# A change to a kernel

A Trainium2 kernel in raw Bass. Each change is traced through the code before it is run; then its result is given, and at the end why.

## The inputs

From the reference program:

~~~python
kernel_name = 'mk_prb_d1_jaxref_r2_1632b0'
~~~

The reference program's inputs, by name, type and shape:

~~~text
L0_attn_x: float32 [8, 1024, 512]
L0_attn_wq: float32 [512, 16, 32]
L0_attn_wk: float32 [512, 16, 32]
L0_attn_wv: float32 [512, 16, 32]
L0_attn_wo: float32 [512, 512]
L0_attn_omega: float32 [128, 32]
L0_attn_ln1_g: float32 [512]
L0_attn_ln1_b: float32 [512]
L0_attn_w1: float32 [512, 2048]
L0_attn_b1: float32 [2048]
L0_attn_w2: float32 [2048, 512]
L0_attn_b2: float32 [512]
L0_attn_ln2_g: float32 [512]
L0_attn_ln2_b: float32 [512]
L0_ffn_W_r: float32 [512, 512]
L0_ffn_W_k: float32 [512, 512]
L0_ffn_W_v: float32 [512, 512]
L0_ffn_mu_r: float32 [512]
L0_ffn_mu_k: float32 [512]
~~~

## The kernel

This version passes the check below. Parts that the changes do not touch are left out, as marked.

~~~python
import concourse.bass as bass
from concourse import mybir
from collections import namedtuple
from contextlib import ExitStack, nullcontext
FP32 = mybir.dt.float32
FP32R = mybir.dt.float32r
ALU = mybir.AluOpType
ACT = mybir.ActivationFunctionType
AX = mybir.AxisListType
P = 128
D = 512
H = 16
KD = D // H
M = 128
FF = 2048
NC = D // P
HC = P // KD
FC = FF // P
KW = KD + 2
TG = 2
GT = TG * P
W = D
KB = 1024
SBUF_START, SBUF_END = 16512, 229344
ATTEND = (("wk_hi", 8192), ("wk_lo", 8192), ("wr_hi", 8192), ("wr_lo", 8192), ("mix0_hi", 4096), ("mix0_lo", 4096),
# ... lines 26 to 33 left out
ATTEND_LATE = (("sq", 128), ("top", 128), ("below", 128), ("den", 128), ("rden", 128), ("mask", 32), ("n1_stats", 64),
               ("n1_mv", 32), ("n1_base", 32), ("n1_negmean", 32), ("n1_power", 32), ("n1_rstd", 32), ("n1_shift", 32),
               ("gain", 2048), ("offset", 2048), ("y_turned", 4096))
FFN_ALONE = (("hid0", 2048), ("hid1", 2048), ("bias2", 2048), ("gain2", 2048), ("offset2", 2048), ("bias1", 64),
             ("n2_stats", 64), ("n2_base", 32), ("n2_negmean", 32), ("n2_power", 32), ("n2_rstd", 32), ("n2_shift", 32))
FFN_LATE = (("t3_2_lo", 1024), ("t3_3_hi", 1024), ("t3_3_lo", 1024), ("t3_4_hi", 1024),
            ("t3_4_lo", 1024), ("t3_5_hi", 1024), ("t3_5_lo", 1024), ("t3_6_hi", 1024), ("t3_6_lo", 1024),
            ("t3_7_lo", 1024), ("hs", 2048))
FFN_OVER = (("wa0_hi", "wk_hi", 0), ("wa0_lo", "wk_hi", 4096), ("wb0_hi", "wk_hi", 8192), ("wb0_lo", "wk_hi", 12288),
# ... lines 43 to 58 left out
KEYS_OVER = (("wk_hi", "wk_hi", 0), ("wk_lo", "wk_lo", 0), ("wq_hi", "wr_hi", 0), ("wq_lo", "wr_lo", 0),
# ... lines 60 to 67 left out
SHARED = (("wk_hi", (P, NC, D), FP32R), ("wk_lo", (P, NC, D), FP32R), ("wr_hi", (P, NC, D), FP32R),
# ... lines 69 to 75 left out
KEYS_LATE = (("z_sum", 8192), ("z_all", 8192), ("kv_out", 2176), ("fold_rows", 128), ("z_turned", 2048), ("z_rows", 256), ("floor", 512), ("om4", 512),
             ("sq", 128), ("top", 128), ("below", 128), ("n0_stats", 64), ("n0_mv", 32), ("n0_base", 32),
             ("n0_negmean", 32), ("n0_power", 32), ("n0_rstd", 32), ("n0_shift", 32))
USCALE = float(KD) ** -0.25
FLOOR = 1e-6 * float(M) ** 0.5
EPS0, EPS1 = 1e-5, 1e-6
TERMS = ((0, 0), (0, 1), (1, 0))
class Scope:
    def __init__(self, nc, name, places=None, shared=()):
        self.nc, self.name, self.places, self.shared, self.sems = nc, name, places, shared, []
    def sbuf_tensor(self, name, shape, dt):
        if name in self.shared:
            return nullcontext(self.shared[name])
        if self.places is None:
            return self.nc.sbuf_tensor(self.name + name, shape, dt)
        return nullcontext(self.nc.alloc_sbuf_tensor_at(self.name + name, shape, dt, offset=self.places[name]))
    def psum_tensor(self, name, shape, dt):
        return self.nc.psum_tensor(self.name + name, shape, dt)
    def sem(self, name):
        self.sems.append(self.nc.alloc_semaphore(self.name + name))
        return self.sems[-1]
def end_of(nc, *scopes):
    nc.all_engine_barrier()
    nc.clear_and_free_semaphores([s for scope in scopes for s in scope.sems])
    nc.all_engine_barrier()
Early = namedtuple("Early", "scope q_loaded x_loaded mu_loaded carried diff_ready mix_full mix_hi mix_ready sums_stored k_full0 k_full1")
Programs = namedtuple("Programs", "sync gpsimd scalar vector tensor scope")
def lay_out(at, *tensors):
    places = {}
    for name, size in tensors:
        places[name] = at
        at += size
    assert at <= SBUF_END
    return places, at
def tile_of(cols, t):
    return cols.rearrange("p (n t) -> p t n", t=TG)[:, t]
def load_turned(sp, dst, src, loaded):
    for b in range(HC):
        sp.dma_start(dst[b * KD:(b + 1) * KD, :, :].rearrange("p c (a n) -> p c a n", a=HC),
                     src.rearrange("(a i) (c b) n -> b i c a n", a=HC, b=HC)[b]).then_inc(loaded, 16)
class Bank:
    def __init__(self, mem, ctx, name):
        self.t = ctx.enter_context(mem.psum_tensor(name, [P, W], FP32))
        self.full = mem.sem(name + "_full")
        self.free = mem.sem(name + "_free")
BankAt = namedtuple("BankAt", "t")
class Pair:
    def __init__(self, mem, ctx, name, shape):
        self.hi = ctx.enter_context(mem.sbuf_tensor(name + "_hi", shape, FP32R))
        self.lo = ctx.enter_context(mem.sbuf_tensor(name + "_lo", shape, FP32R))
    def __getitem__(self, key):
        return (self.hi[key], self.lo[key])
def f32(ap):
    return ap.bitcast(FP32)
def wait(eng, sem, value):
    if isinstance(value, int) and value <= 0:
        return
    eng.wait_ge(sem, value)
def wait_alone(eng, sem, value, passed):
    wait(eng, sem, value)
    eng.sem_inc(passed, 1)
def product(pe, out, stationary, moving, start, stop):
    for n, (a, b) in enumerate(TERMS):
        last = pe.matmul(out, stationary[a], moving[b], start=start and n == 0,
                         stop=stop and n == len(TERMS) - 1)
    return last
def halves(bank):
    return bank.t[:, :].rearrange("p (a n) -> p a n", a=2)
def by_half(bank):
    return bank[:, :].rearrange("p (a n) -> p a n", a=2)
def by_head(bank):
    return bank[:, :].rearrange("p (h k) -> p h k", h=H)
def by_group(dram):
    return dram.rearrange("(g t p) d -> g p t d", t=TG, p=P)
def by_pairs(dram):
    return dram.rearrange("(g p t) d -> g p t d", t=TG, p=P)
def row_on_all(vector, n):
    return vector.rearrange("(a n) -> a n", a=1).broadcast_to([P, n])
def make_identity(pool, ident, made):
    pool.memset(ident[:, :], 0.0).then_inc(made, 1)
    pool.wait_ge(made, 1)
    pool.affine_select(out=ident[:, :], in_=ident[:, :], compare_op=ALU.not_equal, fill=1.0, base=0,
                       pattern=[[-1, P]], channel_multiplier=1).then_inc(made, 1)
def split_weights(mem, ctx, name, weights, stages, banks=(), ident=None):
    loaded = [mem.sem(f"{name}_loaded{s}") for s in range(len(stages))]
# ... lines 161 to 165 left out
    for n, (_, dst, turned) in enumerate(weights):
# ... lines 167 to 176 left out
    def load(sp, part=every):
        for n in part:
            src = weights[n][0]
            if n >= ns:
                sp.wait_ge(done, through[n - ns])
            sp.dma_start(stages[n % ns], src).then_inc(loaded[n % ns], 16)
    def turn(pe, at):
        for k, (n, _, _, fill, m) in enumerate(steps):
            if k not in at:
                continue
            pe.wait_ge(loaded[n % ns], 16 * (n // ns + 1))
            if fill >= len(banks):
                pe.wait_ge(done, k - len(banks) + 1)
            for c in range(NC):
                last = pe.transpose(banks[fill % len(banks)].t[:, c * P:(c + 1) * P],
                                    stages[n % ns][:, m, c * P:(c + 1) * P], ident[:, :])
            last.then_inc(turned_full, 1)
    def hi(act, part=every, at=range(len(steps))):
        for k, (n, src, dst, fill, _) in enumerate(steps):
            if n not in part or k not in at:
                continue
            if fill is None:
                act.wait_ge(loaded[n % ns], 16 * (n // ns + 1))
            else:
                act.wait_ge(turned_full, fill + 1)
            act.activation(dst[0], src, ACT.Copy).then_inc(rounded, 1)
    def lo(dve, part=every, at=range(len(steps))):
        for k, (n, src, dst, _, _) in enumerate(steps):
            if n not in part or k not in at:
                continue
            dve.wait_ge(rounded, k + 1)
            dve.tensor_tensor(dst[1], src, f32(dst[0]), ALU.subtract).then_inc(done, 1)
    return load, turn, hi, lo, done, through
class Norm:
    def __init__(self, mem, ctx, name, eps):
        def sb(n, shape):
            return ctx.enter_context(mem.sbuf_tensor(f"{name}_{n}", shape, FP32))
        self.eps = eps
        self.stats = sb("stats", [P, TG, 6])
        self.mv = sb("mv", [P, TG, 2])
        self.base = sb("base", [P, TG])
        self.negmean = sb("negmean", [P, TG])
        self.power = sb("power", [P, TG])
        self.rstd = sb("rstd", [P, TG])
        self.shift = sb("shift", [P, TG])
        self.chain = mem.sem(name + "_chain")
        self.passed = mem.sem(name + "_passed")
        self.root = mem.sem(name + "_root")
        self.ready = mem.sem(name + "_ready")
    def init(self, pool):
        pool.memset(self.power[:, :], -0.5).then_inc(self.root, 1)
    def reduce(self, dve, g, tiles):
        c, n = self.chain, 6
        for t in range(TG):
            dve.bn_stats(self.stats[:, t, :], tiles[t]).then_inc(c, 1)
        for t in range(TG):
            wait_alone(dve, c, g * n + 1 + t, self.passed)
            dve.bn_aggr(self.mv[:, t, :], self.stats[:, t, :]).then_inc(c, 1)
        dve.wait_ge(c, g * n + 4)
        dve.tensor_scalar(self.base[:, :], self.mv[:, :, 1], self.eps, None, ALU.add).then_inc(c, 1)
        dve.tensor_scalar(self.negmean[:, :], self.mv[:, :, 0], -1.0, None, ALU.mult).then_inc(c, 1)
    def invert(self, pool, g):
        pool.wait_ge(self.chain, g * 6 + 6)
        pool.wait_ge(self.root, g + 1)
        pool.tensor_tensor(self.rstd[:, :], self.base[:, :], self.power[:, :], ALU.pow).then_inc(self.root, 1)
        pool.wait_ge(self.root, g + 2)
        pool.tensor_tensor(self.shift[:, :], self.negmean[:, :], self.rstd[:, :], ALU.mult).then_inc(self.ready, 1)
PE_KEYS_END = (("keys", "k", 0, -1), ("keys", "k", 1, -1), ("keys", "kv", 0, -3), ("keys", "proj", 0, -2),
# ... lines 245 to 250 left out
DVE_KEYS_END = (("keys", "v_sum", 1, -2), ("keys", "sq_q", 0, -2), ("keys", "sq_q", 1, -2), ("keys", "turn_k", 0, -1),
# ... lines 252 to 260 left out
ACT_KEYS_END = (("keys", "k", 0, -1), ("keys", "k", 1, -1), ("keys", "exp", 0, -2), ("keys", "exp", 1, -2),
# ... lines 262 to 270 left out
POOL_KEYS_END = (("keys", "z", 0, -2), ("keys", "z", 1, -2), ("keys", "z", 2, -2), ("keys", "z", 3, -2),
                 ("keys", "z", 4, -2), ("keys", "z", 5, -2), ("keys", "z", 6, -2), ("keys", "z", 7, -2),
                 ("next", "diff", 0, 0), ("keys", "z", 0, -1), ("keys", "z", 1, -1), ("keys", "z", 2, -1),
                 ("keys", "z", 3, -1), ("next", "mix", 0, 0), ("keys", "z", 4, -1), ("keys", "z", 5, -1),
                 ("keys", "z", 6, -1), ("keys", "z", 7, -1))
SP_KEYS_END = (("next", "w", 0, 0), ("next", "w", 1, 0), ("next", "w", 2, 0), ("keys", "u", 0, -2),
               ("keys", "kt_out", 0, -1), ("keys", "kt_in", 0, -1), ("next", "w", 3, 0), ("next", "w", 4, 0),
               ("keys", "u", 0, -1), ("next", "x", 0, 0), ("next", "mu", 0, 0), ("next", "w", 5, 0),
               ("keys", "sums", 0, -2), ("next", "w", 6, 0), ("next", "q", 0, 0), ("next", "w", 7, 0),
               ("keys", "sums", 0, -1))
def keys_pass(nc, places, shared, shared_banks, early, wo, w_r, w_k, w_v, mu_r, mu_k, x, wq, wk, wv, omega, xn_d, xT_d, xt_d, kt_d, u_d, kv_d, n_batches, groups_per_batch):
    G = n_batches * groups_per_batch
    GB = groups_per_batch
    x_g, xn_g = by_pairs(x), by_pairs(xn_d)
    mem = Scope(nc, "keys_", places, {name: shared[name] for name in ("omegaT", "ident", "sq_all")})
    ctx = ExitStack()
    with ctx:
        def sb(name, shape, dt=FP32):
            return ctx.enter_context(mem.sbuf_tensor(name, shape, dt))
        def sem(name):
            return mem.sem(name)
# ... lines 292 to 296 left out
        xn = sb("xn", [P, TG, D])
        xT = [Pair(mem, ctx, f"xT{n}", [P, NC, GT]) for n in range(2)]
        xT_whole = [sb(f"xT_whole{n}", [P, NC, GT]) for n in range(2)]
        xn_turned = sb("xn_turned", [P, H, KD, TG])
        uk_turned = sb("uk_turned", [P, H, KD, TG])
# ... lines 302 to 307 left out
        kT = [sb(f"kT{n}", [P, NC, GT]) for n in range(2)]
# ... lines 309 to 327 left out
        ring = [*shared_banks, ctx.enter_context(mem.psum_tensor("ring2", [P, W], FP32))]
        sums = ctx.enter_context(mem.psum_tensor("sums", [P, W], FP32))
        feat = [Bank(mem, ctx, f"feat{j}") for j in range(HC)]
        k_bank, q_bank, v_bank = (ring[0], ring[1]), (ring[2], ring[0]), (ring[1], ring[2])
        sp_passed, pool_passed = sem("sp_passed"), sem("pool_passed")
        ident_made = sem("ident_made")
        omega_loaded, omega_turned = sem("omega_loaded"), sem("omega_turned")
        omega_ready = sem("omega_ready")
        x_loaded, xn_ready, xn_stored = sem("x_loaded"), sem("xn_ready"), sem("xn_stored")
        first_turned, x_split = sem("first_turned"), sem("x_split")
        x_turned, xt_stored, xt_loaded = sem("x_turned"), sem("xt_stored"), [sem(f"xt_loaded{n}") for n in range(2)]
        k_turned, kt_stored, k_loaded = sem("k_turned"), sem("kt_stored"), [sem(f"k_loaded{n}") for n in range(2)]
        v_added = sem("v_added")
        kv_full, kv_added = sem("kv_full"), sem("kv_added")
        k_full, k_free = [sem(f"k_full{t}") for t in range(TG)], [sem(f"k_free{t}") for t in range(TG)]
# ... lines 343 to 346 left out
        xT_stored = sem("xT_stored")
# ... lines 348 to 357 left out
        for n, src in (("k", wk), ("q", wq), ("v", wv)):
# ... lines 359 to 367 left out
        for n, src in (("k", w_k), ("r", w_r), ("v", w_v), ("o", wo)):
# ... lines 369 to 376 left out
        def matrix(n):
            return range(n * n_w // 3, (n + 1) * n_w // 3)
        def pieces(g):
            return range(NC) if g == G - 1 else range((g + 1) % GB, (g + 1) % GB + 1) if g >= GB - 1 else ()
        def pieces_before(g):
            return max(0, g - GB + 1)
        def fold_bank(g, c):
            return feat[c].t if g == G - 1 else sums
        def first_bank(n):
            return (sums, ring[2])[n]
        def rows(j):
            return slice(j * KD, (j + 1) * KD)
        PE_BODY = [("k", 0, 1), ("k", 1, 1), ("kv", 0, -1), ("proj", 0, 0), ("q", 0, 1), ("q", 1, 1), ("v", 0, 1),
                   ("proj", 1, 0), ("fold", 0, -1), ("v", 1, 1)]
        DVE_BODY = [("v_sum", 1, 0), ("sq_q", 0, 0), ("sq_q", 1, 0), ("turn_k", 0, 1), ("turn_k", 1, 1),
                    ("kv", 0, -1), ("top", 0, 0), ("sq", 0, 1), ("stats", 0, 3), ("z", 0, -1), ("split", 0, 2), ("split", 1, 2),
                    ("top", 1, 0), ("sq", 1, 1), ("v_sum", 0, 1), ("turn_q", 0, 1), ("turn_q", 1, 1), ("turn_x", 0, 3)]
        ACT_BODY = [("k", 0, 1), ("k", 1, 1), ("exp", 0, 0), ("exp", 1, 0), ("exp", 2, 0), ("exp", 3, 0),
                    ("split", 0, 2), ("split", 1, 2), ("q", 0, 1), ("q", 1, 1), ("norm", 0, 3), ("v_out", 0, 1),
                    ("fold", 0, -1), ("exp", 4, 0), ("exp", 5, 0), ("exp", 6, 0), ("exp", 7, 0), ("v_out", 1, 1)]
        POOL_BODY = [("z", 0, 0), ("z", 1, 0), ("stats", 0, 3), ("z", 2, 0), ("z", 3, 0), ("z", 4, 0), ("z", 5, 0),
                     ("z", 6, 0), ("z", 7, 0)]
        SP_BODY = [("u", 0, 0), ("xt_in", 0, 2), ("kt_out", 0, 1), ("kt_in", 0, 1), ("whole", 0, 2), ("sums", 0, -1),
                   ("x", 0, 4), ("xn", 0, 3), ("xt_out", 0, 3)]
        HEAD = [("x", 0, 0), ("stats", 0, 0), ("half", 0, 0), ("weights", 0, 0), ("norm", 0, 0), ("half", 1, 0), ("first", 0, 0), ("first", 1, 0),
                ("x", 0, 1), ("xn", 0, 0), ("turn_x", 0, 0), ("xt_out", 0, 0), ("xt_in", 0, 0), ("stats", 0, 1),
                ("weights", 1, 0), ("k", 0, 0), ("norm", 0, 1), ("xn", 0, 1), ("x", 0, 2), ("turn_x", 0, 1),
                ("weights", 2, 0), ("k", 1, 0), ("turn_k", 0, 0), ("sq", 0, 0), ("turn_k", 1, 0), ("sq", 1, 0),
                ("xt_out", 0, 1), ("xt_in", 0, 1), ("whole", 0, 0), ("kt_out", 0, 0), ("kt_in", 0, 0), ("whole", 0, 1),
                ("q", 0, 0), ("stats", 0, 2), ("q", 1, 0), ("split", 0, 1), ("split", 1, 1), ("norm", 0, 2), ("x", 0, 3),
                ("xn", 0, 2), ("v", 0, 0), ("v_out", 0, 0), ("v_sum", 0, 0), ("turn_q", 0, 0), ("turn_q", 1, 0),
                ("turn_x", 0, 2), ("xt_out", 0, 2), ("v", 1, 0), ("v_out", 1, 0)]
        def run(eng, do, order, head=HEAD):
            def body(g, b, i):
                for job, n, lead in order:
                    if isinstance(g, int) and not 0 <= g + lead < G:
                        continue
                    own_b, own_i = (i + lead) // GB, (i + lead) % GB
                    if job == "fold" and not pieces(g + lead) or job == "sums" and NC - 1 not in pieces(g + lead):
                        continue
                    do(job, n, g + lead, b + own_b if own_b else b, own_i)
            for job, n, g in head:
                do(job, n, g, 0, g)
            for g in range(G - 2):
                body(g, g // GB, g % GB)
        def last_groups(do, do_next, order):
            for where, job, n, g in order:
                if where == "next":
                    do_next(job, n)
                elif job == "fold" and not pieces(G + g) or job == "sums" and NC - 1 not in pieces(G + g):
                    continue
                else:
                    do(job, n, G + g, (G + g) // GB, (G + g) % GB)
        block = ctx.enter_context(nc.Block())
        @block.sync
        def _(sp):
            def do(job, n, g, b, i):
                if job == "x":
                    wait(sp, xn_ready, TG * g)
                    sp.dma_start(xin[:, :, :], x_g[g]).then_inc(x_loaded, 16)
                    if isinstance(g, int) and g == 0:
                        for j in range(HC):
                            sp.dma_start(om4[:, j * KD:(j + 1) * KD], omega).then_inc(omega_loaded, 16)
                        load_w(sp)
                if job == "xn":
                    sp.wait_ge(xn_ready, TG * g + TG)
                    sp.dma_start(xn_g[g], xn[:, :, :]).then_inc(xn_stored, 16)
                if job == "xt_out":
                    wait_alone(sp, x_turned, TG * g + TG, sp_passed)
                    sp.dma_start(xt_d[g], xn_turned[:, :, :, :].rearrange("p b j t -> p b (j t)")).then_inc(xt_stored, 16)
                if job == "xt_in":
                    sp.wait_ge(xt_stored, 16 * g + 16)
                    wait(sp, x_split, 2 * (g - 1))
                    if g > 1:
                        wait_alone(sp, xT_stored, 16 * (g - 1), sp_passed)
                    load_turned(sp, xT_whole[g % 2], xt_d[g], xt_loaded[g % 2])
                if job == "whole":
                    wait_alone(sp, xt_loaded[g % 2], 64 * (g // 2 + 1), sp_passed)
                    sp.dma_start(xT_d[g], xT_whole[g % 2][:, :, :]).then_inc(xT_stored, 16)
                if job == "kt_out":
                    wait_alone(sp, k_turned, TG * g + TG, sp_passed)
                    sp.dma_start(kt_d[g], uk_turned[:, :, :, :].rearrange("p b j t -> p b (j t)")).then_inc(kt_stored, 16)
                if job == "kt_in":
                    wait_alone(sp, kt_stored, 16 * g + 16, sp_passed)
                    for j in range(HC):
                        wait(sp, feat[j].full, TG * (g - 1))
                    load_turned(sp, kT[g % 2], kt_d[g], k_loaded[g % 2])
                if job == "u":
                    wait_alone(sp, u_turned, TG * g + TG, sp_passed)
                    sp.dma_start(u_d[g], uq_turned[:, :, :, :].rearrange("p b j t -> p b (j t)")).then_inc(u_stored, 16)
                if job == "sums":
                    b = (g + 1) // GB - 1
                    wait_alone(sp, fold_out, NC * b + NC, sp_passed)
                    sp.dma_start(kv_d[b], kv_out[:, :, :].rearrange("p h k -> p (h k)")).then_inc(sums_stored, 16)
            def do_next(job, n):
                if job == "mu":
                    for m, src in enumerate((mu_k, mu_r)):
                        with nc.allow_non_contiguous_dma(reason="one vector of the model width"):
                            sp.dma_start(mu_next[:, m, :], src.rearrange("(c p) -> p c", p=P)).then_inc(early.mu_loaded, 16)
                if job == "w":
                    if n == 0:
                        sp.wait_ge(xn_ready, TG * G)
                    if n == 1:
                        sp.wait_ge(x_turned, TG * G)
                        sp.wait_ge(xn_stored, 16 * G)
                    if n == 3:
                        sp.wait_ge(xT_stored, 16 * G)
                        sp.wait_ge(x_split, 2 * G)
                    load_next(sp, (n,))
                if job == "x":
                    sp.wait_ge(early.carried, 1)
                    sp.dma_start(xT_next[:, :, 1:1 + GT], xT_d[0]).then_inc(early.x_loaded, 16)
                if job == "q":
                    for j in range(HC):
# ... lines 491 to 493 left out
            run(sp, do, SP_BODY)
            last_groups(do, do_next, SP_KEYS_END)
            sp.wait_ge(xn_stored, 16 * G)
            sp.wait_ge(xt_stored, 16 * G)
            sp.wait_ge(kt_stored, 16 * G)
            sp.wait_ge(xT_stored, 16 * G)
            sp.wait_ge(u_stored, 16 * G)
        @block.gpsimd
        def _(pool):
# ... lines 503 to 529 left out
            def do_next(job, n):
                if job == "diff":
                    pool.wait_ge(early.carried, 1)
                    pool.wait_ge(early.x_loaded, 16)
                    pool.wait_ge(u_turned, TG * G)
                    pool.tensor_tensor(diff_next[:, :, :], xT_next[:, :, 1:1 + GT], xT_next[:, :, 0:GT], ALU.subtract)\
                        .then_inc(early.diff_ready, 1)
                if job == "mix":
                    pool.wait_ge(early.mix_hi, 1)
                    pool.tensor_tensor(mix_next[1][:, :, :], mixed_next[:, :, :], f32(mix_next[0][:, :, :]), ALU.subtract)\
                        .then_inc(early.mix_ready, 1)
            run(pool, do, POOL_BODY)
            last_groups(do, do_next, POOL_KEYS_END)
        @block.scalar
        def _(act):
            act.wait_ge(omega_turned, 1)
            act.activation(omT[:, :], sums[:, 0:M], ACT.Copy).then_inc(omega_ready, 1)
            def do(job, n, g, b, i):
                if job == "half":
# ... lines 549 to 551 left out
                if job == "norm":
                    act.wait_ge(norm.ready, g + 1)
                    wait(act, x_turned, TG * g)
                    wait(act, xn_stored, 16 * g)
                    if g == 1:
# ... lines 557 to 561 left out
                    act.wait_ge(first_turned, n + 1)
                    act.activation(xT[0].hi[:, 2 * n:2 * n + 2, :], by_half(first_bank(n)), ACT.Copy).then_inc(xT_hi, 1)
                if job == "split":
                    act.wait_ge(xt_loaded[g % 2], 64 * (g // 2 + 1))
                    for t in range(TG):
                        wait(act, v_full[t], g - 1)
                    act.activation(xT[g % 2].hi[:, 2 * n:2 * n + 2, :], xT_whole[g % 2][:, 2 * n:2 * n + 2, :], ACT.Copy)\
# ... lines 569 to 575 left out
                if job == "k":
                    act.wait_ge(k_full[n], g + 1)
                    wait(act, k_turned, TG * (g - 1) + n + 1)
                    wait(act, sq_ready[n], g)
                    act.activation(uk[:, n, :], k_bank[n][:, :], ACT.Copy, scale=USCALE)
# ... lines 581 to 610 left out
            def do_next(job, n):
                if job == "hi":
                    for t in range(TG):
                        act.wait_ge((k_full, q_full, v_full, v_full)[n // 4][t], G)
                    hi_next(act, at=(n,))
                if job == "mix":
                    act.wait_ge(early.mix_full, 1)
                    act.activation(mix_next[0][:, :, :], mixed_next[:, :, :], ACT.Copy).then_inc(early.mix_hi, 1)
            run(act, do, ACT_BODY)
            last_groups(do, do_next, ACT_KEYS_END)
        @block.vector
        def _(dve):
            def do(job, n, g, b, i):
# ... lines 624 to 635 left out
                    dve.tensor_tensor(xT[g % 2].lo[:, 2 * n:2 * n + 2, :], xT_whole[g % 2][:, 2 * n:2 * n + 2, :],
                                      f32(xT[g % 2].hi[:, 2 * n:2 * n + 2, :]), ALU.subtract).then_inc(x_split, 1)
                if job == "turn_x":
                    wait(dve, xt_stored, 16 * g)
                    for t in range(TG):
                        dve.wait_ge(xn_ready, TG * g + t + 1)
                        dve.transpose(xn_turned[:, :, :, t], xn[:, t, :].rearrange("p (b k) -> p b k", k=KD)).then_inc(x_turned, 1)
                if job == "turn_k":
                    dve.wait_ge(k_free[n], g + 1)
                    wait(dve, kt_stored, 16 * g)
                    dve.transpose(uk_turned[:, :, :, n], uk[:, n, :].rearrange("p (b k) -> p b k", k=KD)).then_inc(k_turned, 1)
                if job == "v_sum":
                    total = v_sum[g // GB % 2]
# ... lines 649 to 691 left out
                if job == "kv":
# ... lines 693 to 697 left out
                    if i == 0:
                        dve.tensor_copy(total, sums[:, :]).then_inc(kv_added, 1)
                    else:
                        dve.tensor_tensor(total, sums[:, :], total, ALU.add).then_inc(kv_added, 1)
            def do_next(job, n):
                if job == "first":
                    for t in range(TG):
                        dve.wait_ge(sq_ready[t], G)
                    dve.memset(xT_next[:, :, 0:1], 0.0).then_inc(early.carried, 1)
                if job == "lo":
                    lo_next(dve, at=(n,))
                if job == "mixed":
                    dve.wait_ge(early.mu_loaded, 16 * 2)
                    dve.wait_ge(early.diff_ready, 1)
                    dve.wait_ge(k_turned, TG * G)
                    for c in range(NC):
                        last_mix = dve.scalar_tensor_tensor(out=mixed_next[:, c, :], in0=diff_next[:, c, :],
                                                            scalar=mu_next[:, 0, c:c + 1], in1=xT_next[:, c, 0:GT],
                                                            op0=ALU.mult, op1=ALU.add)
                    last_mix.then_inc(early.mix_full, 1)
            run(dve, do, DVE_BODY)
            last_groups(do, do_next, DVE_KEYS_END)
        @block.tensor
        def _(pe):
            pe.wait_ge(omega_loaded, 16 * HC)
            pe.wait_ge(ident_made, 2)
            pe.transpose(sums[:, 0:P], om4[:, :], ident[:, :]).then_inc(omega_turned, 1)
            pe.wait_ge(omega_ready, 1)
            def do(job, n, g, b, i):
# ... lines 727 to 754 left out
                        last = product(pe, bank[:, :], tile, w[job][:, c, :], start=c == 0, stop=c == NC - 1)
                    last.then_inc(full, 1)
                if job == "proj":
                    pe.wait_ge(k_loaded[g % 2], 64 * (g // 2 + 1))
                    wait(pe, e_ready[1 - n], NC * g + NC if n == 1 else NC * g)
                    for c in range(NC):
                        for j in range(HC):
# ... lines 762 to 808 left out
            def do_next(job, n):
# ... lines 810 to 813 left out
                if job == "k":
                    pe.wait_ge(early.mix_ready, 1)
                    pe.wait_ge(next_split, 10 + n)
                    for a in range(2):
                        at = 2 * n + a
                        for c in range(NC):
                            last = product(pe, ring[n][:, a * GT:(a + 1) * GT],
                                           [part[:, c, at * P:(at + 1) * P] for part in w_next["k"]],
                                           [part[:, c, :] for part in mix_next], start=c == 0, stop=c == NC - 1)
                    last.then_inc((early.k_full0, early.k_full1)[n], 1)
            run(pe, do, PE_BODY)
            last_groups(do, do_next, PE_KEYS_END)
# ... lines 826 to 829 left out
def attend_pass(nc, places, shared, shared_banks, early, ln1_g, ln1_b, w2, xn_d, xT_d, u_d, kv_d, y_d, yT_d, r_d,
                den_d, rden_d, part_d, n_batches, groups_per_batch):
    G = n_batches * groups_per_batch
    GB = groups_per_batch
    S = GB * GT
# ... lines 835 to 837 left out
    with ctx:
        def sb(name, shape, dt=FP32):
            return ctx.enter_context(mem.sbuf_tensor(name, shape, dt))
        def sem(name):
            return mem.sem(name)
# ... lines 843 to 877 left out
        turn = ctx.enter_context(mem.psum_tensor("turn", [P, W], FP32))
# ... lines 879 to 882 left out
        sp_passed = sem("sp_passed")
# ... lines 884 to 906 left out
        PE_BODY = [("num", 0, -1), ("num", 1, -1), ("num", 2, -1), ("num", 3, -1), ("max", 0, 0), ("k", 0, 0),
                   ("max", 1, 0), ("k", 1, 0), ("r", 0, 0), ("below", 0, 0), ("feat", 0, 0), ("r", 1, 0), ("out", 0, 0),
                   ("feat", 1, 0), ("out", 1, 0), ("wo", 0, -1), ("wo", 1, -1)]
        DVE_BODY = [("top", 0, 0), ("top", 1, 0), ("recip", 0, -1), ("below", 0, 0), ("mix", 0, 1), ("exp", 0, 0),
                    ("o", 0, -1), ("out", 0, 0), ("turn_y", 0, -2), ("hi", 1, 0), ("out", 1, 0), ("mix", 1, 1), ("wo", 0, -1),
                    ("wo", 1, -1), ("stats", 0, -1), ("part_lo", 0, 0)]
        ACT_BODY = [("num", 0, -1), ("num", 1, -1), ("num", 2, -1), ("num", 3, -1), ("norm", 0, -2), ("k", 0, 0),
                    ("k", 1, 0), ("below", 0, 0), ("kv", 0, 0), ("r", 0, 0), ("exp", 0, 0), ("mix", 0, 1), ("r", 1, 0),
                    ("oT", 0, -1), ("exp", 1, 0), ("mix", 1, 1), ("part_hi", 0, 0)]
        POOL_BODY = [("diff", 0, 1), ("k", 0, 0), ("k", 1, 0), ("norm", 0, -2), ("mix", 0, 1), ("oT", 0, -1),
                     ("stats", 0, -1), ("mix", 1, 1),
                   ("part_sums", 0, 0)]
        SP_BODY = [("load_x", 0, 1), ("q", 0, 1), ("den_store", 0, -1), ("den_load", 0, -1), ("rden_store", 0, -1),
# ... lines 920 to 922 left out
        HEAD = [("mix", 1)]
        OF_BATCH = {"kv": 0, "part_load": 0, "part_sums": 0, "part_hi": 1, "part_lo": 2, "part_store": 3}
        def run(eng, do, order):
            def body(g, b, i):
                for job, n, lead in order:
                    if isinstance(g, int) and not 0 <= g + lead < G:
                        continue
                    if job in OF_BATCH and i != OF_BATCH[job]:
                        continue
                    do(job, n, g + lead, b, (i + lead) % GB)
            for job, n in HEAD:
                do(job, n, 0, 0, 0)
            for g in range(G - 1):
                body(g, g // GB, g % GB)
        def load_kv(sp, b):
            sp.wait_ge(early.sums_stored, 16 * b + 16)
            sp.dma_start(kv_in[:, :, :, :].rearrange("p c j k -> p (c j k)"), kv_d[b]).then_inc(kv_loaded, 16)
# ... lines 940 to 1046 left out
            def exps(cc, j, g):
                act.wait_ge(feat[j].full, 4 * g + 3 + cc)
                act.activation(feat[j].t[:, :], feat[j].t[:, :], ACT.Exp).then_inc(e_ready[j], 1)
# ... lines 1050 to 1184 left out
            def rows(j):
                return slice(j * KD, (j + 1) * KD)
# ... lines 1187 to 1272 left out
def feed_forward_pass(nc, places, left, ident, x, w1, b1, w2, b2, ln2_g, ln2_b, y_d, yT_d, r_d, part_d, out, n_groups):
    G = n_groups
    x_g, y_g, r_g, out_g = by_group(x), by_group(y_d), by_group(r_d), by_group(out)
    NH = FC // 2
    HB = 4
    NQ = 3
    Q = D // 2
    mem = Scope(nc, "ffn_", places)
    ctx = ExitStack()
    with ctx:
        def sb(name, shape, dt=FP32):
            return ctx.enter_context(mem.sbuf_tensor(name, shape, dt))
        def sem(name):
            return mem.sem(name)
# ... lines 1287 to 1307 left out
        sums = [result[0].t, hidden[2].t, hidden[3].t, result[1].t]
        sp_passed = sem("sp_passed")
# ... lines 1310 to 1330 left out
        def stage(k):
            return stages[k % len(stages)].rearrange("p (c n) -> p c n", c=pieces[k][2])
        loaded = [sem(f"w3_loaded{n}") for n in range(len(stages))]
        rounded, w_split = sem("w3_rounded"), sem("w3_split")
        ns = len(stages)
        PE_BODY = [("w1", 1, 0), ("w1", 2, 0), ("w2", 0, 0), ("w1", 3, 0), ("w2", 1, 0), ("w1", 4, 0), ("w2", 2, 0),
                   ("w1", 5, 0), ("w2", 3, 0), ("w1", 6, 0), ("w2", 4, 0), ("w1", 7, 0), ("w2", 5, 0),
                   ("w2", 6, 0), ("w1", 0, 1), ("w2", 7, 0)]
        ACT_BODY = [("w1", 1, 0), ("hs", 1, 0), ("w1", 2, 0), ("end", 0, -1), ("hs", 2, 0), ("w1", 3, 0), ("hs", 3, 0),
                    ("w1", 4, 0), ("hs", 4, 0), ("w1", 5, 0), ("hs", 5, 0), ("w1", 6, 0), ("hs", 6, 0), ("turn", 0, 1),
                    ("w1", 7, 0), ("hs", 7, 0), ("w1", 0, 1), ("hs", 0, 1)]
        DVE_BODY = [("w1", 1, 0), ("hs", 1, 0), ("stats", 0, -1), ("w1", 2, 0), ("hs", 2, 0), ("w1", 3, 0), ("hs", 3, 0),
# ... lines 1343 to 1345 left out
        POOL_BODY = [("end", 0, 0)]
        SP_BODY = [("t", 2, 0), ("t", 3, 0), ("t", 4, 0), ("end", 0, -1), ("base", 0, 0), ("t", 5, 0), ("t", 6, 0),
                   ("t", 7, 0), ("y", 0, 1), ("t", 0, 1), ("t", 1, 1)]
        def run(eng, do, order, head=()):
            for job, n, g in head:
                do(job, n, g)
            for g in range(1, G):
                for job, n, lead in order:
                    if g + lead < G:
                        do(job, n, g + lead)
        def step(g, n):
            return NH * (g - 1) + n
        def bank_use(g, n):
            return n // HB if g == 0 else NH // HB + NH // 2 * (g - 1) + n // 2
        def room(n):
            return ((left.k_full, G), (left.r_full, G), (left.r_full, G), (left.out_full, G), (left.num_full, NC * G),
                    (left.num_full, NC * G), (left.wo_full, G), (left.wo_full, G))[n]
# ... lines 1363 to 1428 left out
            def rest():
                run(sp, do, SP_BODY)
                do("end", 0, G - 1)
# ... lines 1432 to 1454 left out
            def rest():
                run(pool, do, POOL_BODY)
# ... lines 1457 to 1529 left out
            def rest():
                run(act, do, ACT_BODY, (("w1", 0, 1), ("hs", 0, 1)))
                do("end", 0, G - 1)
# ... lines 1533 to 1631 left out
            def rest():
                run(dve, do, DVE_BODY, (("w1", 0, 1), ("hs", 0, 1)))
                do("stats", 0, G - 1)
# ... lines 1635 to 1690 left out
            def rest():
                run(pe, do, PE_BODY, (("w1", 0, 1),))
            return do, rest
        return Programs(sync, gpsimd, scalar, vector, tensor, mem), y_loaded, stored
PE_CROSSING = (("attend", "num", 0, -2), ("attend", "num", 1, -2), ("attend", "num", 2, -2), ("attend", "num", 3, -2),
# ... lines 1696 to 1705 left out
DVE_CROSSING = (("attend", "top", 0, -1), ("attend", "top", 1, -1), ("attend", "recip", 0, -2),
# ... lines 1707 to 1715 left out
ACT_CROSSING = (("attend", "num", 0, -2), ("attend", "num", 1, -2), ("attend", "num", 2, -2), ("attend", "num", 3, -2),
# ... lines 1717 to 1725 left out
POOL_CROSSING = (("attend", "norm", 0, -3), ("attend", "k", 0, -1), ("attend", "k", 1, -1), ("attend", "oT", 0, -2),
                 ("attend", "stats", 0, -2), ("attend", "norm", 0, -2), ("attend", "oT", 0, -1),
                 ("ffn", "base", 0, 0), ("attend", "stats", 0, -1), ("attend", "norm", 0, -1), ("ffn", "end", 0, 0))
SP_CROSSING = (("attend", "part_store", 0, -1), ("attend", "den_store", 0, -2), ("attend", "xb", 0, -2), ("attend", "den_load", 0, -2),
# ... lines 1730 to 1739 left out
def performer_and_gated_block(nc, x, wq, wk, wv, wo, omega, ln1_g, ln1_b, w1, b1, w2, b2, ln2_g, ln2_b,
                              w_r, w_k, w_v, mu_r, mu_k, out):
    B, S, _ = x.shape
    n_groups = B * S // GT
    rows = [B * S, D]
    x_rows = x.rearrange("b s d -> (b s) d")
    out_rows = out.rearrange("b s d -> (b s) d")
    xn_d = nc.dram_tensor("xn_d", rows, FP32, kind="Internal").ap()
    xT_d = nc.dram_tensor("xT_d", [n_groups, P, NC, GT], FP32, kind="Internal").ap()
    xt_d = nc.dram_tensor("xt_d", [n_groups, P, H, KD * TG], FP32, kind="Internal").ap()
    kt_d = nc.dram_tensor("kt_d", [n_groups, P, H, KD * TG], FP32, kind="Internal").ap()
    u_d = nc.dram_tensor("u_d", [n_groups, P, H, KD * TG], FP32, kind="Internal").ap()
    y_d = nc.dram_tensor("y_d", rows, FP32, kind="Internal").ap()
    yT_d = nc.dram_tensor("yT_d", [n_groups, P, H, KD * TG], FP32, kind="Internal").ap()
    r_d = nc.dram_tensor("r_d", rows, FP32, kind="Internal").ap()
    kv_d = nc.dram_tensor("kv_d", [B, P, H * KW], FP32, kind="Internal").ap()
    places, alone = lay_out(SBUF_START, *ATTEND)
    keys_places, _ = lay_out(alone, *KEYS_LATE)
# ... lines 1758 to 1762 left out
        keys_places[name] = places[over] + at
    scope = Scope(nc, "early_")
    early = Early(scope, *[scope.sem(name) for name in Early._fields[1:]])
    shared = {name: nc.alloc_sbuf_tensor_at("shared_" + name, list(shape), dt, offset=places[name])
              for name, shape, dt in SHARED}
    shared_banks = [nc.alloc_psum_tensor(f"shared_bank{n}", [P, W], FP32) for n in range(TG)]
    keys_pass(nc, keys_places, shared, shared_banks, early, wo, w_r, w_k, w_v, mu_r, mu_k, x_rows, wq, wk, wv, omega, xn_d, xT_d, xt_d, kt_d, u_d,
              kv_d, B, S // GT)
    den_d = nc.dram_tensor("den_d", [n_groups, HC, NC, GT], FP32, kind="Internal").ap()
    rden_d = nc.dram_tensor("rden_d", [n_groups, HC, NC, GT], FP32, kind="Internal").ap()
    part_d = nc.dram_tensor("part_d", [FC // 2, P, 4, 2, D // 2], FP32, kind="Internal").ap()
# ... lines 1774 to 1779 left out
    def crossing(eng, attend_do, ffn_do, order):
        for where, job, n, g in order:
            if where == "attend":
                attend_do(job, n, n_groups + g, B - 1, S // GT + g)
            else:
                ffn_do(job, n, g)
    with nc.Block() as block:
        @block.sync
        def _(sp):
            attend_do, (ffn_do, ffn_rest) = attend.sync(sp), ffn.sync(sp)
            crossing(sp, attend_do, ffn_do, SP_CROSSING)
            ffn_rest()
            sp.wait_ge(y_loaded, 16 * n_groups)
            sp.wait_ge(stored, 16 * n_groups + 16)
        @block.gpsimd
        def _(pool):
            attend_do, (ffn_do, ffn_rest) = attend.gpsimd(pool), ffn.gpsimd(pool)
            crossing(pool, attend_do, ffn_do, POOL_CROSSING)
            ffn_rest()
        @block.scalar
        def _(act):
            attend_do, (ffn_do, ffn_rest) = attend.scalar(act), ffn.scalar(act)
            crossing(act, attend_do, ffn_do, ACT_CROSSING)
            ffn_rest()
        @block.vector
        def _(dve):
            attend_do, (ffn_do, ffn_rest) = attend.vector(dve), ffn.vector(dve)
            crossing(dve, attend_do, ffn_do, DVE_CROSSING)
            ffn_rest()
        @block.tensor
        def _(pe):
            attend_do, (ffn_do, ffn_rest) = attend.tensor(pe), ffn.tensor(pe)
            crossing(pe, attend_do, ffn_do, PE_CROSSING)
            ffn_rest()
    end_of(nc, attend.scope, ffn.scope, early.scope)
_INS = ['L0_attn_x', 'L0_attn_wq', 'L0_attn_wk', 'L0_attn_wv', 'L0_attn_wo', 'L0_attn_omega', 'L0_attn_ln1_g',
        'L0_attn_ln1_b', 'L0_attn_w1', 'L0_attn_b1', 'L0_attn_w2', 'L0_attn_b2', 'L0_attn_ln2_g', 'L0_attn_ln2_b',
        'L0_ffn_W_r', 'L0_ffn_W_k', 'L0_ffn_W_v', 'L0_ffn_mu_r', 'L0_ffn_mu_k']
_OUTS = [((8, 1024, 512), 'float32')]
def kernel(**inputs):
# ... lines 1820 to 1825 left out
    for name in _INS:
        a = _np.ascontiguousarray(inputs[name])
        arrays[f"in_{name}_dram"] = a
        args.append(nc.dram_tensor(f"in_{name}_dram", a.shape, _mybir.dt.from_np(a.dtype), kind="ExternalInput").ap())
    for i, (shape, dtype) in enumerate(_OUTS):
        dt = _mybir.dt.from_np(_np.dtype(dtype))
        args.append(nc.dram_tensor(f"out_{i}_dram", shape, dt, kind="ExternalOutput").ap())
# ... lines 1833 to 1837 left out
~~~

## The check

Each version is built for the chip and then run in the instruction-level simulator with its race detector on. The run must end, and the outputs must be finite and agree with the reference within bounds. A version can fail by a data race, a semaphore race, a deadlock, NaN or inf, wrong values, a read of memory that it has not written, or a refusal by the build. The simulator fills memory that was never written with NaN and refuses most reads of bytes that still belong to an earlier tile. The race detector takes semaphore waits and drains, with what follows from them, as order. Queue order serves between TensorE's matmuls and transposes, except in the row-tile case below; on another engine it does not order a compute instruction's write after an earlier compute instruction's read, whatever the distance. It also counts as data races, when nothing orders them, two engines on one PSUM bank and 32-partition quadrant, reads included; two matmuls from different row tiles of one tiling mode into one bank and quadrant; and two Pool instructions in which different Q7 cores both read or both write the same 16 partitions, the cores being counted from each operand's start partition. A wait on an engine's compute instruction covers its earlier compute instructions. Most reads of SBUF or PSUM bytes last written under another tensor's name are refused, padding included.

## Change 1, to the kernel above

~~~diff
--- before.py
+++ after.py
@@ -113,6 +113,12 @@
     for b in range(HC):
         sp.dma_start(dst[b * KD:(b + 1) * KD, :, :].rearrange("p c (a n) -> p c a n", a=HC),
                      src.rearrange("(a i) (c b) n -> b i c a n", a=HC, b=HC)[b]).then_inc(loaded, 16)
+def put_turned(sp, dst, src, loaded):
+    for a in range(HC):
+        for b in range(HC):
+            sp.dma_start(dst[b * KD:(b + 1) * KD, :, a * KD * TG:(a + 1) * KD * TG],
+                         src[a * KD:(a + 1) * KD, b:H:HC, :, :].rearrange("p c k t -> p c (k t)"))\
+                .then_inc(loaded, 16)
 class Bank:
     def __init__(self, mem, ctx, name):
         self.t = ctx.enter_context(mem.psum_tensor(name, [P, W], FP32))
@@ -274,11 +280,11 @@
                  ("keys", "z", 3, -1), ("next", "mix", 0, 0), ("keys", "z", 4, -1), ("keys", "z", 5, -1),
                  ("keys", "z", 6, -1), ("keys", "z", 7, -1))
 SP_KEYS_END = (("next", "w", 0, 0), ("next", "w", 1, 0), ("next", "w", 2, 0), ("keys", "u", 0, -2),
-               ("keys", "kt_out", 0, -1), ("keys", "kt_in", 0, -1), ("next", "w", 3, 0), ("next", "w", 4, 0),
+               ("keys", "kt", 0, -1), ("next", "w", 3, 0), ("next", "w", 4, 0),
                ("keys", "u", 0, -1), ("next", "x", 0, 0), ("next", "mu", 0, 0), ("next", "w", 5, 0),
                ("keys", "sums", 0, -2), ("next", "w", 6, 0), ("next", "q", 0, 0), ("next", "w", 7, 0),
                ("keys", "sums", 0, -1))
-def keys_pass(nc, places, shared, shared_banks, early, wo, w_r, w_k, w_v, mu_r, mu_k, x, wq, wk, wv, omega, xn_d, xT_d, xt_d, kt_d, u_d, kv_d, n_batches, groups_per_batch):
+def keys_pass(nc, places, shared, shared_banks, early, wo, w_r, w_k, w_v, mu_r, mu_k, x, wq, wk, wv, omega, xn_d, xT_d, u_d, kv_d, n_batches, groups_per_batch):
     G = n_batches * groups_per_batch
     GB = groups_per_batch
     x_g, xn_g = by_pairs(x), by_pairs(xn_d)
@@ -335,8 +341,8 @@
         omega_ready = sem("omega_ready")
         x_loaded, xn_ready, xn_stored = sem("x_loaded"), sem("xn_ready"), sem("xn_stored")
         first_turned, x_split = sem("first_turned"), sem("x_split")
-        x_turned, xt_stored, xt_loaded = sem("x_turned"), sem("xt_stored"), [sem(f"xt_loaded{n}") for n in range(2)]
-        k_turned, kt_stored, k_loaded = sem("k_turned"), sem("kt_stored"), [sem(f"k_loaded{n}") for n in range(2)]
+        x_turned, xt_loaded = sem("x_turned"), [sem(f"xt_loaded{n}") for n in range(2)]
+        k_turned, k_loaded = sem("k_turned"), [sem(f"k_loaded{n}") for n in range(2)]
         v_added = sem("v_added")
         kv_full, kv_added = sem("kv_full"), sem("kv_added")
         k_full, k_free = [sem(f"k_full{t}") for t in range(TG)], [sem(f"k_free{t}") for t in range(TG)]
@@ -396,16 +402,16 @@
                     ("fold", 0, -1), ("exp", 4, 0), ("exp", 5, 0), ("exp", 6, 0), ("exp", 7, 0), ("v_out", 1, 1)]
         POOL_BODY = [("z", 0, 0), ("z", 1, 0), ("stats", 0, 3), ("z", 2, 0), ("z", 3, 0), ("z", 4, 0), ("z", 5, 0),
                      ("z", 6, 0), ("z", 7, 0)]
-        SP_BODY = [("u", 0, 0), ("xt_in", 0, 2), ("kt_out", 0, 1), ("kt_in", 0, 1), ("whole", 0, 2), ("sums", 0, -1),
-                   ("x", 0, 4), ("xn", 0, 3), ("xt_out", 0, 3)]
+        SP_BODY = [("u", 0, 0), ("kt", 0, 1), ("whole", 0, 2), ("sums", 0, -1),
+                   ("x", 0, 4), ("xn", 0, 3), ("xt", 0, 3)]
         HEAD = [("x", 0, 0), ("stats", 0, 0), ("half", 0, 0), ("weights", 0, 0), ("norm", 0, 0), ("half", 1, 0), ("first", 0, 0), ("first", 1, 0),
-                ("x", 0, 1), ("xn", 0, 0), ("turn_x", 0, 0), ("xt_out", 0, 0), ("xt_in", 0, 0), ("stats", 0, 1),
+                ("x", 0, 1), ("xn", 0, 0), ("turn_x", 0, 0), ("xt", 0, 0), ("stats", 0, 1),
                 ("weights", 1, 0), ("k", 0, 0), ("norm", 0, 1), ("xn", 0, 1), ("x", 0, 2), ("turn_x", 0, 1),
                 ("weights", 2, 0), ("k", 1, 0), ("turn_k", 0, 0), ("sq", 0, 0), ("turn_k", 1, 0), ("sq", 1, 0),
-                ("xt_out", 0, 1), ("xt_in", 0, 1), ("whole", 0, 0), ("kt_out", 0, 0), ("kt_in", 0, 0), ("whole", 0, 1),
+                ("xt", 0, 1), ("whole", 0, 0), ("kt", 0, 0), ("whole", 0, 1),
                 ("q", 0, 0), ("stats", 0, 2), ("q", 1, 0), ("split", 0, 1), ("split", 1, 1), ("norm", 0, 2), ("x", 0, 3),
                 ("xn", 0, 2), ("v", 0, 0), ("v_out", 0, 0), ("v_sum", 0, 0), ("turn_q", 0, 0), ("turn_q", 1, 0),
-                ("turn_x", 0, 2), ("xt_out", 0, 2), ("v", 1, 0), ("v_out", 1, 0)]
+                ("turn_x", 0, 2), ("xt", 0, 2), ("v", 1, 0), ("v_out", 1, 0)]
         def run(eng, do, order, head=HEAD):
             def body(g, b, i):
                 for job, n, lead in order:
@@ -441,26 +447,20 @@
                 if job == "xn":
                     sp.wait_ge(xn_ready, TG * g + TG)
                     sp.dma_start(xn_g[g], xn[:, :, :]).then_inc(xn_stored, 16)
-                if job == "xt_out":
+                if job == "xt":
                     wait_alone(sp, x_turned, TG * g + TG, sp_passed)
-                    sp.dma_start(xt_d[g], xn_turned[:, :, :, :].rearrange("p b j t -> p b (j t)")).then_inc(xt_stored, 16)
-                if job == "xt_in":
-                    sp.wait_ge(xt_stored, 16 * g + 16)
                     wait(sp, x_split, 2 * (g - 1))
                     if g > 1:
                         wait_alone(sp, xT_stored, 16 * (g - 1), sp_passed)
-                    load_turned(sp, xT_whole[g % 2], xt_d[g], xt_loaded[g % 2])
+                    put_turned(sp, xT_whole[g % 2], xn_turned, xt_loaded[g % 2])
                 if job == "whole":
-                    wait_alone(sp, xt_loaded[g % 2], 64 * (g // 2 + 1), sp_passed)
+                    wait_alone(sp, xt_loaded[g % 2], 256 * (g // 2 + 1), sp_passed)
                     sp.dma_start(xT_d[g], xT_whole[g % 2][:, :, :]).then_inc(xT_stored, 16)
-                if job == "kt_out":
+                if job == "kt":
                     wait_alone(sp, k_turned, TG * g + TG, sp_passed)
-                    sp.dma_start(kt_d[g], uk_turned[:, :, :, :].rearrange("p b j t -> p b (j t)")).then_inc(kt_stored, 16)
-                if job == "kt_in":
-                    wait_alone(sp, kt_stored, 16 * g + 16, sp_passed)
                     for j in range(HC):
                         wait(sp, feat[j].full, TG * (g - 1))
-                    load_turned(sp, kT[g % 2], kt_d[g], k_loaded[g % 2])
+                    put_turned(sp, kT[g % 2], uk_turned, k_loaded[g % 2])
                 if job == "u":
                     wait_alone(sp, u_turned, TG * g + TG, sp_passed)
                     sp.dma_start(u_d[g], uq_turned[:, :, :, :].rearrange("p b j t -> p b (j t)")).then_inc(u_stored, 16)
@@ -494,8 +494,9 @@
             run(sp, do, SP_BODY)
             last_groups(do, do_next, SP_KEYS_END)
             sp.wait_ge(xn_stored, 16 * G)
-            sp.wait_ge(xt_stored, 16 * G)
-            sp.wait_ge(kt_stored, 16 * G)
+            for n in range(2):
+                sp.wait_ge(xt_loaded[n], 256 * (G // 2))
+                sp.wait_ge(k_loaded[n], 256 * (G // 2))
             sp.wait_ge(xT_stored, 16 * G)
             sp.wait_ge(u_stored, 16 * G)
         @block.gpsimd
@@ -562,7 +563,7 @@
                     act.wait_ge(first_turned, n + 1)
                     act.activation(xT[0].hi[:, 2 * n:2 * n + 2, :], by_half(first_bank(n)), ACT.Copy).then_inc(xT_hi, 1)
                 if job == "split":
-                    act.wait_ge(xt_loaded[g % 2], 64 * (g // 2 + 1))
+                    act.wait_ge(xt_loaded[g % 2], 256 * (g // 2 + 1))
                     for t in range(TG):
                         wait(act, v_full[t], g - 1)
                     act.activation(xT[g % 2].hi[:, 2 * n:2 * n + 2, :], xT_whole[g % 2][:, 2 * n:2 * n + 2, :], ACT.Copy)\
@@ -636,13 +637,13 @@
                     dve.tensor_tensor(xT[g % 2].lo[:, 2 * n:2 * n + 2, :], xT_whole[g % 2][:, 2 * n:2 * n + 2, :],
                                       f32(xT[g % 2].hi[:, 2 * n:2 * n + 2, :]), ALU.subtract).then_inc(x_split, 1)
                 if job == "turn_x":
-                    wait(dve, xt_stored, 16 * g)
+                    wait(dve, xt_loaded[(g - 1) % 2], 256 * ((g + 1) // 2))
                     for t in range(TG):
                         dve.wait_ge(xn_ready, TG * g + t + 1)
                         dve.transpose(xn_turned[:, :, :, t], xn[:, t, :].rearrange("p (b k) -> p b k", k=KD)).then_inc(x_turned, 1)
                 if job == "turn_k":
                     dve.wait_ge(k_free[n], g + 1)
-                    wait(dve, kt_stored, 16 * g)
+                    wait(dve, k_loaded[(g - 1) % 2], 256 * ((g + 1) // 2))
                     dve.transpose(uk_turned[:, :, :, n], uk[:, n, :].rearrange("p (b k) -> p b k", k=KD)).then_inc(k_turned, 1)
                 if job == "v_sum":
                     total = v_sum[g // GB % 2]
@@ -755,7 +756,7 @@
                         last = product(pe, bank[:, :], tile, w[job][:, c, :], start=c == 0, stop=c == NC - 1)
                     last.then_inc(full, 1)
                 if job == "proj":
-                    pe.wait_ge(k_loaded[g % 2], 64 * (g // 2 + 1))
+                    pe.wait_ge(k_loaded[g % 2], 256 * (g // 2 + 1))
                     wait(pe, e_ready[1 - n], NC * g + NC if n == 1 else NC * g)
                     for c in range(NC):
                         for j in range(HC):
@@ -1746,8 +1747,6 @@
     out_rows = out.rearrange("b s d -> (b s) d")
     xn_d = nc.dram_tensor("xn_d", rows, FP32, kind="Internal").ap()
     xT_d = nc.dram_tensor("xT_d", [n_groups, P, NC, GT], FP32, kind="Internal").ap()
-    xt_d = nc.dram_tensor("xt_d", [n_groups, P, H, KD * TG], FP32, kind="Internal").ap()
-    kt_d = nc.dram_tensor("kt_d", [n_groups, P, H, KD * TG], FP32, kind="Internal").ap()
     u_d = nc.dram_tensor("u_d", [n_groups, P, H, KD * TG], FP32, kind="Internal").ap()
     y_d = nc.dram_tensor("y_d", rows, FP32, kind="Internal").ap()
     yT_d = nc.dram_tensor("yT_d", [n_groups, P, H, KD * TG], FP32, kind="Internal").ap()
@@ -1766,7 +1765,7 @@
     shared = {name: nc.alloc_sbuf_tensor_at("shared_" + name, list(shape), dt, offset=places[name])
               for name, shape, dt in SHARED}
     shared_banks = [nc.alloc_psum_tensor(f"shared_bank{n}", [P, W], FP32) for n in range(TG)]
-    keys_pass(nc, keys_places, shared, shared_banks, early, wo, w_r, w_k, w_v, mu_r, mu_k, x_rows, wq, wk, wv, omega, xn_d, xT_d, xt_d, kt_d, u_d,
+    keys_pass(nc, keys_places, shared, shared_banks, early, wo, w_r, w_k, w_v, mu_r, mu_k, x_rows, wq, wk, wv, omega, xn_d, xT_d, u_d,
               kv_d, B, S // GT)
     den_d = nc.dram_tensor("den_d", [n_groups, HC, NC, GT], FP32, kind="Internal").ap()
     rden_d = nc.dram_tensor("rden_d", [n_groups, HC, NC, GT], FP32, kind="Internal").ap()
~~~

### Trace

1. The diff, hunk by hunk.
- `put_turned`: 16 SBUF-to-SBUF DMAs, each +16 on `loaded`.
- `SP_KEYS_END`: `kt_out`/`kt_in` become `kt`; `xt_d`, `kt_d` leave the signature.
- Semaphores `xt_stored`, `kt_stored` removed.
- `SP_BODY`: `xt_in` (lead 2, second place) and `xt_out` (lead 3, last place) become `xt` (lead 3, last place); `kt` at lead 1. `HEAD`: `xt` for groups 0, 1, 2, `kt` for 0.
- SP jobs: `xt` writes `xT_whole[g % 2]` from `xn_turned`, `kt` writes `kT[g % 2]` from `uk_turned`; `whole` waits on 256 per use.
- SP tail: waits on `xt_loaded[n]`, `k_loaded[n]` at `256 * (G // 2)`.
- ACT `split` and PE `proj`: 64 becomes 256.
- DVE `turn_x`, `turn_k`: wait on `xt_loaded[(g-1)%2]`, `k_loaded[(g-1)%2]`.
- DRAM tensors and call argument removed.

2. Sizes. The output is (8, 1024, 512) and GT = 256, so G = 32, GB = 4; HC = 4, KD = 32, TG = 2. The body loop runs g = 0..29.

3. Does `put_turned` move the same elements? The old source was `xt_d[g]` = [p, head, n] with p = (a i), head = (c b), n = (j t) of 64; the destination was `dst[b*32 + i, c, a*64 + n]`. The new source is partitions `a*32..a*32+32`, heads `b:H:HC` = b, b+4, b+8, b+12 = 4c + b, and `(k t)` of 64 contiguous elements. For a = 1, b = 2: source partitions 32..63, heads 2, 6, 10, 14; destination partitions 64..95, columns 64..127. Both sides are [32, 4, 64] fp32, so the mapping is unchanged. Partitions come from dim 0 on both sides, the last dim is contiguous, there is no cast and no PSUM operand, so the transfer is legal on the SP queue. The 16 destination blocks are disjoint.

4. Counts. Sixteen DMAs of +16 give 256 per use. Group g is use g//2 + 1 of its parity, so `256 * (g // 2 + 1)` is right: g = 0 → 256, g = 5 → 768, g = 31 → 4096. For `turn_x` at g, the previous group's use is (g-1)//2 + 1 = (g+1)//2: g = 0 → 0 (skipped by `wait`), g = 1 → `xt_loaded[0]` ≥ 256, g = 2 → `xt_loaded[1]` ≥ 256, g = 3 → `xt_loaded[0]` ≥ 512. That covers the DMA reads of `xn_turned` before the next transpose writes it. The tail value 256·16 = 4096 equals the last use. The Trainium skill, "DMA: Bandwidth & Descriptors", warns that two DMAs in flight on one semaphore can fill each other's count; every wait here is for a whole use, and `xt(g+2)` is issued only after `whole(g)`'s wait on the same queue and after `x_split` ≥ 2(g+1). The arithmetic holds.

5. Waits that left with the removed blocks. `xt_in`'s `xt_stored` wait and `kt_in`'s `kt_stored` wait ordered DRAM write before read and have no object now. The `x_split`, `xT_stored` and `feat[j].full` waits stay. Every group still gets one `xt`: 0..2 in `HEAD`, 3..31 in bodies 0..28.

6. Does the `x_split` wait stay satisfiable in its new place? `xt` holds `wait(sp, x_split, 2 * (g - 1))`. `x_split` counts 2 per group: the passing tail waits `x_split` ≥ 2G, and the DVE `split` line increments once for each n. In the passing code `xt_in(2)` sat in body 0 and needed 2, and DVE's `split(1)` waits behind ACT's split of `xT_whole[1]`. If group 0 did not count, 2G = 64 could not be reached from groups 1..31 alone, so group 0's two increments come from the `first` job, whose DVE lines are left out (lines 624 to 635). The threshold 2(g-1) then means groups 0..g-2 are split, exactly the last reader of slot g % 2.

7. HEAD on SP: `x0`, `x1`, `xn0`, `xt0`, `xn1`, `x2`, `xt1`, `whole0`, `kt0`, `whole1`, `x3`, `xn2`, `xt2`. `xt0`, `xt1` have thresholds ≤ 0. `xt2` needs `x_turned` ≥ 6, `x_split` ≥ 2 and `xT_stored` ≥ 16, raised by `whole0` earlier on the queue. DVE's `turn_x(2)` needs `xt_loaded[1]` ≥ 256 from `xt1`, already issued. `xt1` needs `turn_x(1)`, which needs `xt0`. `kt0` needs `turn_k(0)`, whose new wait is 0. No cycle in the head.

8. Body g on SP: `u(g)`, `kt(g+1)`, `whole(g+2)`, `sums(g-1)`, `x(g+4)`, `xn(g+3)`, `xt(g+3)`. `xt(g+3)` needs:
- `x_turned` ≥ 2(g+3)+2, from DVE's last job of body g, `turn_x(g+3)`, which needs `xt(g+2)`, issued in body g-1 (g = 0: `xt2` in the head).
- `x_split` ≥ 2(g+2), groups up to g+1, split by DVE in body g-1 or the head.
- `xT_stored` ≥ 16(g+2), from `whole(g+1)`, issued one body earlier.
Body 0: `xt3` into slot 1 needs 8, 4, 32; `whole1` gives 32. Body 14: `xt17` needs 36, 32, 256. Body 28: `xt31` needs 64, 60, 480. Body 29: `whole31` needs 4096 on `xt_loaded[1]`. `split(g+2)` on ACT now finds its data issued a body earlier than before. All of these point backward.

9. Can `xT_stored` ≥ 16(g-1) be met by the wrong DMA? At `xt(g)`, `whole(g-1)` is already issued: body 0 issues `whole2` before `xt3`. `xt3` waits for 32, while `whole0`, `whole1`, `whole2` are all issued on that one semaphore. In the passing order `xt_in(g+2)` stood before `whole(g+2)` and after `whole(g+1)`: `xt_in(2)` waited for 16 with `whole0` and `whole1` issued, and `xt_in(3)` for 32 with `whole2` issued. So a count one short of the issued total existed before. What kept it unambiguous must be checked, since `whole` has no wait on `xT_stored`.

10. Passing order: `whole0`, `whole1` are adjacent but for `kt_out0`, `kt_in0`, with no printed wait on `xT_stored` between them; then `xt_in(2)` waits for 16. `whole1` could supply part of those 16 on the chip. The new order is `whole0`, `whole1`, wait 16 (`xt2`), `whole2`, wait 32 (`xt3`), `whole3`: the sequence of increments and waits on this semaphore is identical, wait(16(g-1)) between `whole(g-1)` and `whole(g)`. The printed lines give no order between the completions of `whole(g-2)` and `whole(g-1)` beyond same queue, same shape, 128 partitions. The change neither adds nor removes one: the removed `kt_stored` wait concerned a different DMA. This stays a residual risk rather than a fault introduced here.

11. `kt(g)`: needs `k_turned` ≥ 2g+2 and `feat[j].full` ≥ 2(g-1), which covers PE's reads of `kT[g % 2]` in `proj(g-2)`. `turn_k(g+1)` needs `kt(g)`, issued in body g-1. `kt31` is in `SP_KEYS_END`, waiting on `turn_k` in `DVE_KEYS_END`, mostly left out, and that needs `kt30` from body 29. Closed by the loop order.

12. Overlays at the end of the pass. `xn_turned` and `uk_turned` are read by DMA over the same span as before, but their completion is now signalled on `xt_loaded`/`k_loaded`. `w` at n == 1 waits on `x_turned` and `xn_stored`; `whole31`'s wait for 4096 on the SP queue precedes it and covers all reads of `xn_turned`, as the `xt_stored` wait did. For `uk_turned`, the old `kt_in(31)` wait on `kt_stored` ordered the last read before `w3` and everything after it on SP. Now `kt31`'s reads are still in flight when `w3`, `w4` issue; the later `u(31)` wait on `u_turned` and the tail wait follow. `KEYS_OVER` and the stage list are left out, so whether a stage of `w3`/`w4` lies over `uk_turned` cannot be read. The printed n == 3 waits name `xT_stored` and `x_split`, the readers of `xT_whole`, which points to those bytes.

13. Weighing. Mapping, counts and queue order close, and no cycle appears. The riskiest new access is `kt31`'s read of `uk_turned` without the former SP wait; the printed cover is PE's `k_loaded` ≥ 4096 wait in `proj` and the tail `sp.wait_ge(k_loaded[n], 256 * (G // 2))`. A data race through an unseen overlay is the likeliest failure, then a semaphore race on `xT_stored`. The forecast is a pass.

Verdict before the run: it passes the check (chance of passing: 66 in 100).

### Result

The version failed with a semaphore race.

~~~text
SemaphoreRace: SP (I-211) waits for semaphore $162 keys_xT_stored >= 16, which can be met by SP (I-181) (incremented it to 16) and also by SP (I-202) (incremented it to 32): on hardware the wait may pass after either.
~~~

## Trying a fix

The first threshold of 16 on `xT_stored` belongs to `xt` of group 2 in `HEAD`. `whole` of group 0 (I-181) takes the count to 16 and `whole` of group 1 (I-202) to 32. The gap of 21 is sixteen `put_turned` DMAs, two `wait_alone` calls of two instructions each, and the store. Both stores are in flight, so 16 may mix their increments. Formerly `kt_in` waited on `kt_stored` between them; that wait likely carried their order, and its removal with `kt_out` exposed the partial count, which step 10 takes for inherited. At `xt` of group g exactly g stores are issued, so a wait for 16g counts all, without new semaphores. The same removal left the last read of `uk_turned` without an SP wait before `w` 3, where an overlay is possible; that wait is restored.

~~~diff
--- before.py
+++ after.py
@@ -452,5 +452,5 @@
                     wait(sp, x_split, 2 * (g - 1))
                     if g > 1:
-                        wait_alone(sp, xT_stored, 16 * (g - 1), sp_passed)
+                        wait_alone(sp, xT_stored, 16 * g, sp_passed)
                     put_turned(sp, xT_whole[g % 2], xn_turned, xt_loaded[g % 2])
                 if job == "whole":
@@ -481,4 +481,5 @@
                         sp.wait_ge(xn_stored, 16 * G)
                     if n == 3:
+                        sp.wait_ge(k_loaded[(G - 1) % 2], 256 * (G // 2))
                         sp.wait_ge(xT_stored, 16 * G)
                         sp.wait_ge(x_split, 2 * G)
~~~

At `xt` of groups 2, 3 and 31 the issued stores total 32, 48 and 496, exactly the new thresholds, and the next store follows the wait. All of them are earlier on SP, so no cycle arises. The wait before `w` 3 needs only `kt` of group 31, already issued, at 4096. The remaining risk is another order that the removed DRAM waits carried for left-out lines, such as `sums_stored` or an overlay. A pass is more likely. Chance of passing: 74 in 100.

The patched version passed the check.

The pass confirms that counting every issued store removes the race; it was not run on a chip. It cures the fault and gives up overlap: `xt(g)` now also waits for `whole(g-1)`, which uses the other slot. A semaphore per parity would avoid that. "exactly g stores are issued" fails at g = 1, where none is, but `if g > 1` skips it. The `k_loaded` wait guesses at left-out overlays and was not tested alone.

## Why change 1 failed

The rule is in the Trainium skill, "DMA: Bandwidth & Descriptors": each SDMA engine adds 1 to the semaphore as its share lands, so a later DMA on the same semaphore can fill an earlier one's count.

The same wait stands in the original kernel. Besides the `kt_stored` wait between the two stores, `xt_in(2)` there waited for `xt_stored` ≥ 48, which `xt_out(2)`, issued after both, had to complete. By that page an engine's increment lands after all its earlier writes, and these 128-partition DMAs use all 16 engines, so those waits covered the earlier stores. An increment that a wait does not count is safe when it is ordered after the wait or after the increments that the wait counted. The `kt_stored` wait gave the increments of `whole(1)` the second order, after those of `whole(0)`. That the detector credited this is inferred. The change removed both waits. What is left there waits on `k_turned` and on `xt_loaded[1]`, raised by `xt(1)`, which was issued before `whole(0)`.

A chip is exposed too (not run): `put_turned` could overwrite `xT_whole[0]` while `whole(0)` still reads it.

The trace in hindsight. Steps 9 and 10 reached the right wait and released it. Step 10 says "the removed `kt_stored` wait concerned a different DMA" and calls the sequence on `xT_stored` "identical". It compared only that one semaphore and assumed that a wait on another DMA orders nothing. The original `HEAD` shows `("whole", 0, 0), ("kt_out", 0, 0), ("kt_in", 0, 0), ("whole", 0, 1)`: a DMA issued after the first store and waited for before the second. So step 10's "The change neither adds nor removes one" is false. So are its claims about the passing order that "`whole1` could supply part of those 16 on the chip" and that the printed lines give no order between the two completions, and its close, "a residual risk rather than a fault introduced here".

Step 5 is false in the same way: the `xt_stored` and `kt_stored` waits "have no object now", yet they also covered the earlier `whole` stores. Step 4 cited the shared-semaphore warning but applied it only to the new counts of 256. Step 7 has `xT_stored` ≥ 16 "raised by `whole0`", although `whole1` is issued by then too. The like credit in step 8 holds by the same page: `whole(g+2)` first waits for `xt(g+2)`, which was issued after `whole(g+1)`, so its increments come after those counted. In the head, `whole(1)` has no such wait. Step 13 ranked an unseen overlay above a race whose lines were printed. Step 6 calls the splits the last reader of slot g % 2, but `whole(g-2)` reads that slot too, and the `xT_stored` wait is there for that read.

The arithmetic of steps 4 and 8 is correct: the thresholds are the ones the code gives. Step 12's doubt about `kt(31)` reading `uk_turned` remains open: the failing run stopped at the other fault, and the patched version adds a wait for it, so neither run shows whether an overlay lies there.

To carry over. When a change removes a DMA completion wait from an issuing queue, list the DMAs issued earlier on that queue that the wait also covered. It covers them where the awaited DMA runs on every engine that they use. Then recheck every remaining wait whose threshold is below the total already issued on its semaphore. Such a wait is safe if the increments that it does not count are ordered after it or after those that it counts.
